# A change to a kernel

A Trainium2 kernel in Tile. Each change is traced through the code before it is run; then its result is given, and at the end why.

## The inputs

From the reference program:

~~~python
kernel_name = 'mk_adj_resnorm_d4_adj_512_45ee3c'
~~~

The reference program's inputs, by name, type and shape:

~~~text
x: float32 [2708, 512]
adj: float32 [2708, 2708]
L0_gnn_W: float32 [512, 512]
L0_gnn_b: float32 [512]
L1_gnn_W: float32 [512, 512]
L1_gnn_b: float32 [512]
L2_gnn_W_stack: float32 [2, 512, 1024]
L3_gnn_W: float32 [8, 512, 64]
L3_gnn_b: float32 [8, 64]
~~~

## The kernel

This version passes the check below. Parts that the changes do not touch are left out, as marked.

~~~python
from contextlib import ExitStack
import concourse.bass as bass
import concourse.tile as tile
from concourse import mybir
from concourse.masks import make_identity
from concourse._compat import with_exitstack
FP = mybir.dt.float32
FR = mybir.dt.float32r
BF = mybir.dt.bfloat16
I32 = mybir.dt.int32
U8 = mybir.dt.uint8
AF = mybir.ActivationFunctionType
ALU = mybir.AluOpType
AX = mybir.AxisListType
PSUM = bass.MemoryType.PSUM
DRAM = bass.MemoryType.DRAM
P = 128
N = 2708
D = 512
NB = 22
NP = NB * P
DC = D // P
BANK = 512
CH = [(0, 512), (512, 512), (1024, 512), (1536, 512), (2048, 384), (2432, 276)]
GROUPS = [(0, 4), (4, 8), (8, 12), (12, 16), (16, 19), (19, 22)]
GW = 256
NG = NP // GW
SW = 452
SCHUNKS = [(c, min(SW, N - c)) for c in range(0, N, SW)]
QUARTERS, QW = 4, P // 4
ONLY, REST = 2, 4
LISTS = QUARTERS * ONLY + REST
PAD = 16
FAR = 4096
PAGES, WIDES = 82, 11
TWO = 3
LISTED = (3, 4, 5)
WORD = 16
ROW = D + sum(-(-CH[k][1] // WORD) for k in LISTED)
LN_EPS = 1e-5
DEG_EPS = 1e-8
SLOPE = 0.01
def word_at(i, q):
    return D + (i * P - CH[LISTED[0]][0] + q * QW) // WORD
def rows_of(i):
    return min(P, N - i * P)
class Ordered:
    def __init__(self, tc):
        self.tc, self.last = tc, {}
        for name in ("tensor", "vector", "scalar", "gpsimd", "sync"):
            setattr(self, name, OrderedEngine(self, getattr(tc.nc, name)))
class OrderedEngine:
    def __init__(self, owner, engine):
        self.owner, self.engine = owner, engine
    def __getattr__(self, name):
        call = getattr(self.engine, name)
        def issue(*args, **kw):
            ins = call(*args, **kw)
            engine, last = ins.ins.engine, self.owner.last
            if engine in last:
                self.owner.tc.add_manual_dep(
                    ins.ins,
                    last[engine],
                    mybir.DependencyInfo(
                        mybir.DependencyClass.NoSync, mybir.DependencyReason.DATA
                    ),
                    reason="order of issue",
                )
            last[engine] = ins.ins.name
            return ins
        return issue
class Kernel:
    def __init__(self, ctx, tc, x_in, x_t, adj, adj_t, w0, b0, w1, b1, w2, w2_t, w3, b3, out):
# ... lines 74 to 79 left out
        const = ctx.enter_context(tc.tile_pool(name="const", bufs=1))
        self.small = ctx.enter_context(tc.tile_pool(name="small", bufs=4))
        scratch = ctx.enter_context(tc.tile_pool(name="scratch", bufs=1, space=DRAM))
        tile_ = lambda name, shape, dt: const.tile(shape, dt, tag=name, name=name)
# ... lines 84 to 100 left out
        self.saved = [
            [scratch.tile([P, D], FP, tag=f"x{s}_{i}", name=f"x{s}_{i}") for i in range(NB)]
            for s in range(2)
        ]
        self.rows3 = scratch.tile([NP, ROW], FP, tag="rows3", name="rows3")
        self.saved.append([self.rows3[i * P : (i + 1) * P, :D] for i in range(NB)])
        self.between = [
            scratch.tile([P, D], FP, tag=f"y_{i}", name=f"y_{i}") for i in range(NB)
        ]
        self.masks = [
            scratch.tile([P, NB, w], U8, tag=f"mask{k}", name=f"mask{k}")
            for k, (_, w) in enumerate(CH)
        ]
        self.turned = [
            [
                scratch.tile([P, DC, w], FP, tag=f"t{s}_{k}", name=f"t{s}_{k}")
                for k, (_, w) in enumerate(CH)
            ]
            for s in range(2)
# ... lines 120 to 166 left out
    def load_w(self, pool, src, width, name, bufs=1):
        w = pool.tile([P, DC, width], FP, tag="w", name=name, bufs=bufs)
        self.nc.gpsimd.dma_start(w, src.rearrange("(c p) f -> p c f", p=P))
        return w
    def rsqrt(self, dst, src, eps, nc=None):
        nc = nc or self.nc
        p, n = dst.shape
        v = self.small.tile([P, 4], FP, tag="rs_v", name="rs_v")[:p, :n]
        y = self.small.tile([P, 4], FP, tag="rs_y", name="rs_y")[:p, :n]
        t = self.small.tile([P, 4], FP, tag="rs_t", name="rs_t")[:p, :n]
# ... lines 177 to 183 left out
    def layernorm(self, dst, r, nc=None):
        nc = nc or self.nc
        p = r.shape[0]
        st = self.small.tile([P, 6], FP, tag="ln_st", name="ln_st")[:p]
        mv = self.small.tile([P, 2], FP, tag="ln_mv", name="ln_mv")[:p]
        rstd = self.small.tile([P, 1], FP, tag="ln_r", name="ln_r")[:p]
        nc.vector.bn_stats(st, r)
        nc.vector.bn_aggr(mv, st)
        self.rsqrt(rstd, mv[:, 1:2], LN_EPS, nc)
        nc.vector.tensor_scalar(dst, r, mv[:, 0:1], rstd, ALU.subtract, ALU.mult)
    def transposed(self, pool, src, name):
        ps = pool.tile([P, DC, P], FP, tag="tr", name=f"tr_{name}")
        for c in range(DC):
            self.nc.tensor.transpose(ps[:, c, :], src[:, bass.ts(c, P)], self.ident)
        return ps
    def times_w(self, pool, src, w, lo, name):
        ps = pool.tile([P, D], FP, tag="mm", name=f"mm_{name}")
        for c in range(DC):
            self.nc.tensor.matmul(
                ps, src[:, c, :], w[:, c, lo : lo + D], start=(c == 0), stop=(c == DC - 1)
            )
        return ps
    def attention(self, before, after):
        nc, tc, small = self.nc, self.tc, self.small
        with ExitStack() as ctx:
            pool = lambda name, bufs, **kw: ctx.enter_context(
                tc.tile_pool(name=name, bufs=bufs, **kw)
# ... lines 211 to 215 left out
            x = [gat.tile([P, D], FP, tag=f"x{i}", name=f"x{i}") for i in range(NB)]
            z = [gat.tile([P, D], FP, tag=f"z{i}", name=f"z{i}") for i in range(NB)]
            for i in range(NB):
                nc.gpsimd.dma_start(x[i], before[i])
            wst = gat.tile([P, DC, N], FP, tag="wst", name="wst")
            smat = [gat.tile([P, NP], FP, tag=f"s{k}", name=f"s{k}") for k in range(2)]
            for s in smat:
                nc.gpsimd.memset(s[:, N:], 0.0)
            def scores(i):
                s = smat[i % 2]
                mx = small.tile([P, len(SCHUNKS)], FP, tag="mx", name=f"mx{i}")
                ps = self.transposed(ps_tr, z[i], f"wh{i}")
                wht = turned.tile([P, DC, P], FP, tag="t", name=f"wht{i}")
                nc.vector.tensor_copy(wht, ps)
                for k, (c0, cw) in enumerate(SCHUNKS):
                    sp = ps_mm.tile([P, D], FP, tag="mm", name=f"sp{i}_{k}")
# ... lines 232 to 249 left out
            def softmax(i, mx):
                s = smat[i % 2]
                nmax = small.tile([P, 1], FP, tag="nmax", name=f"nmax{i}")
                den = small.tile([P, 1], FP, tag="den", name=f"den{i}")
                rden = small.tile([P, 1], FP, tag="rden", name=f"rden{i}")
# ... lines 255 to 257 left out
                for c0, cw in SCHUNKS:
                    a = adjp.tile([P, SW], FP, tag="a", name=f"gat_a{i}_{c0}")
# ... lines 260 to 262 left out
            def weigh(i):
                s = smat[i % 2]
                acc = ps_acc.tile([P, D], FP, tag="acc", name=f"acc2_{i}")
                groups = [list(range(c, min(c + 4, NB))) for c in range(0, NB, 4)]
                def turn_group(k):
                    ps = ps_tr.tile([P, 4, P], FP, tag="tr", name=f"etr{i}_{k}")
                    et = etp.tile([P, 4, P], FP, tag="et", name=f"et{i}_{k}")
                    n = len(groups[k])
                    for q, c in enumerate(groups[k]):
                        nc.tensor.transpose(ps[:, q, :], s[:, bass.ts(c, P)], self.ident)
                    if k % 2:
                        nc.vector.tensor_copy(et[:, :n, :], ps[:, :n, :])
                    else:
                        nc.scalar.copy(et[:, :n, :], ps[:, :n, :])
                    return et
                et = turn_group(0)
                for k, group in enumerate(groups):
                    ahead = turn_group(k + 1) if k + 1 < len(groups) else None
                    for q, c in enumerate(group):
                        nc.tensor.matmul(
                            acc, et[:, q, :], z[c], start=(c == 0), stop=(c == NB - 1)
# ... lines 284 to 286 left out
            def finish(i, acc, rden, last):
                r = rows.tile([P, D], FP, tag="row", name=f"r2_{i}")
                nc.vector.scalar_tensor_tensor(r, acc, rden, x[i], ALU.mult, ALU.add)
                if not last:
                    nc.vector.scalar_tensor_tensor(x[i], r, SLOPE, r, ALU.mult, ALU.max)
                    return
                first = rows.tile([P, D], FP, tag="before", name=f"xb{i}", bufs=2)
                nc.gpsimd.dma_start(first, before[i])
                nc.vector.scalar_tensor_tensor(r, r, SLOPE, r, ALU.mult, ALU.max)
                nc.vector.tensor_add(r, r, first)
                self.layernorm(x[i], r)
                nc.gpsimd.dma_start(after[i], x[i])
            for layer in range(2):
                w = self.load_w(wpool, self.w2[layer], 2 * D, f"w_2{layer}")
                for i in range(NB):
                    ps = self.transposed(ps_tr, x[i], f"x{i}")
                    xt = turned.tile([P, DC, P], FP, tag="t", name=f"xt{i}")
                    nc.scalar.copy(xt, ps)
                    ws = rows.tile([P, D], FP, tag="row", name=f"ws{i}")
# ... lines 306 to 319 left out
    def general(self):
        nc, tc, small = self.nc, self.tc, self.small
        ones, ones_b, rdeg, dis = self.ones[:, 0:1], self.ones_b[:, 0:1], self.rdeg, self.dis
        def layer(number, source, weights, scale, bias, epilogue):
            with ExitStack() as ctx:
                pool = lambda name, bufs, **kw: ctx.enter_context(
                    tc.tile_pool(name=name, bufs=bufs, **kw)
# ... lines 327 to 332 left out
                bt = zp.tile([P, D], FP, tag="bias", name=f"g_b{number}")
                nc.gpsimd.dma_start(bt, bias.partition_broadcast(P))
                x = [zp.tile([P, D], FP, tag=f"x{i}", name=f"g_x{i}") for i in range(NB)]
                z = [zp.tile([P, D], FP, tag=f"z{i}", name=f"g_z{i}") for i in range(NB)]
                for i in range(NB):
                    nc.gpsimd.dma_start(x[i], source[i])
                for i in range(NB):
                    xt = turned.tile([P, DC, P], FP, tag="t", name=f"g_xt{i}")
                    nc.scalar.copy(xt, self.transposed(ps_tr, x[i], f"g_x{i}"))
                    ps = self.times_w(ps_mm, xt, w, 0, f"g_z{i}")
                    if scale is None:
                        nc.scalar.copy(z[i], ps)
                    else:
                        nc.scalar.activation(z[i], ps, AF.Copy, scale=scale[:, i : i + 1])
                def count(g, at):
                    some = ap.tile([P, NB, GW], BF, tag="some", name=f"some{g}", bufs=1)
                    part = ap.tile([P, GW], FP, tag="part", name=f"part{g}")
# ... lines 350 to 353 left out
                    def rest():
                        for j in range(GW // P):
                            i = g * (GW // P) + j
                            ps = ps_mm.tile([P, 2], FP, tag="mm", name=f"deg{i}")
                            for c in range(NB):
                                nc.tensor.matmul(
                                    ps[:, 0:1],
                                    some[:, c, bass.ts(j, P)],
                                    ones_b,
                                    start=(c == 0),
                                    stop=(c == NB - 1),
                                )
                            nc.tensor.matmul(
                                ps[:, 1:2], part[:, bass.ts(j, P)], ones, start=True, stop=True
                            )
                            deg = small.tile([P, 2], FP, tag="deg", name=f"deg_sb{i}")
                            nc.vector.tensor_copy(deg, ps)
                            nc.vector.tensor_scalar_max(deg[:, 0:1], deg[:, 0:1], 1.0)
                            nc.vector.reciprocal(rdeg[:, i : i + 1], deg[:, 0:1])
                            self.rsqrt(dis[:, i : i + 1], deg[:, 1:2], DEG_EPS)
                    return rest
                for g in range(NG):
                    at = ap.tile([P, NB, GW], FP, tag="at", name=f"g_at{number}_{g}")
# ... lines 377 to 381 left out
                    for j in range(GW // P):
                        i = g * (GW // P) + j
                        acc = ps_acc.tile([P, D], FP, tag="acc", name=f"g_acc{number}_{i}")
# ... lines 385 to 394 left out
                        r = rows.tile([P, D], FP, tag="row", name=f"g_r{number}_{i}")
                        o = rows.tile([P, D], FP, tag="o", name=f"g_o{number}_{i}")
                        epilogue(i, acc, bt, x[i], z[i], r, o)
        def end0(i, acc, bt, x, z, r, o):
            nc.vector.tensor_add(r, acc, z)
            nc.vector.scalar_tensor_tensor(r, r, rdeg[:, i : i + 1], z, ALU.mult, ALU.add)
            nc.vector.tensor_add(r, r, bt)
            nc.vector.scalar_tensor_tensor(r, r, 0.0, x, ALU.max, ALU.add)
            self.layernorm(o, r)
            nc.gpsimd.dma_start(self.saved[0][i], o)
        def end1(i, acc, bt, x, z, r, o):
            nc.vector.scalar_tensor_tensor(r, acc, dis[:, i : i + 1], bt, ALU.mult, ALU.add)
            nc.vector.tensor_add(r, r, x)
            self.layernorm(o, r)
            nc.gpsimd.dma_start(self.saved[1][i], o)
        def end3(i, acc, bt, x, z, r, o):
            nc.vector.tensor_add(r, acc, bt)
            nc.vector.tensor_add(r, r, x)
            self.layernorm(o, r)
            n = rows_of(i)
            nc.gpsimd.dma_start(self.out[i * P : i * P + n, :], o[:n, :])
# ... lines 416 to 420 left out
    def other_weights(self):
        nc = self.nc
        with self.tc.tile_pool(name="ps_bad", bufs=1, space=PSUM) as ps_bad:
            total = self.small.tile([P, 1], FP, tag="bad_sum", name="bad_sum")
            nc.vector.tensor_reduce(total, self.bad, AX.X, ALU.add)
            ps = ps_bad.tile([P, 1], FP, tag="bad", name="bad_ps")
            nc.tensor.matmul(ps, self.ones, total, start=True, stop=True)
            flag = self.small.tile([P, 1], I32, tag="flag", name="flag")
            nc.vector.tensor_scalar_min(flag, ps, 1.0)
        return nc.values_load(flag[0:1, 0:1])
def blocks_of(k):
    c0, cw = CH[k]
    return [(c0 // P + q, q * P, min(P, cw - q * P)) for q in range(-(-cw // P))]
def lists_of(i):
    if rows_of(i) <= QW:
        return [[QUARTERS * ONLY]] + [[t] for t in range(ONLY)]
    rest = [[QUARTERS * ONLY + t] for t in range(REST)]
    return rest + [[q * ONLY + t for q in range(QUARTERS)] for t in range(ONLY)]
def cost(columns):
    return 4 * columns / 2400
class Layer:
    def __init__(self, number, source, weights, bias):
        self.number, self.source, self.weights, self.bias = number, source, weights, bias
        self.hi, self.lo = [None] * NB, [None] * NB
        self.rows = [None] * NB
        self.acc, self.ht, self.done, self.part = {}, {}, {}, {}
        self.begun = {}
        self.loaded = set()
class Run:
    def __init__(self, *layers):
        self.layers, self.before, self.phase = layers, None, 0
        self.seq = [
            (ly, k, g) for ly in layers for k in range(len(CH)) for g in range(len(GROUPS))
        ]
class Fast:
    def __init__(self, kernel):
        self.k, self.tc = kernel, kernel.tc
        self.nc = Ordered(kernel.tc)
    def page(self, name, dtype=FP, shape=(P, BANK)):
        return self.pages.tile(list(shape), dtype, tag="page", name=name)
    def wide(self, name, shape=(P, D + P)):
        return self.wides.tile(list(shape), FP, tag="wide", name=name)
    def bank(self, half, name, shape=(P, BANK)):
        return self.banks[half % 2].tile(list(shape), FP, tag="bank", name=name)
    def run(self):
        kernel, nc = self.k, self.nc
        with ExitStack() as ctx:
            pool = lambda name, bufs, **kw: ctx.enter_context(
                self.tc.tile_pool(name=name, bufs=bufs, reuse_waits="tile", **kw)
            )
            self.pages, self.wides = pool("pages", PAGES), pool("wides", WIDES)
            self.small, self.lists = pool("small_f", 4), pool("lists", 1)
            self.banks = [pool(f"banks{h}", 4, space=PSUM) for h in range(2)]
            given = [kernel.x_in[bass.ts(i, P), :] for i in range(NB)]
            l0 = Layer(0, given, kernel.w0, kernel.b0)
            l1 = Layer(1, kernel.saved[0], kernel.w1, kernel.b1)
            l3 = Layer(3, kernel.saved[2], kernel.w3, kernel.b3)
            self.attention = attention = Attention(self)
            self.jobs, self.due, self.other, self.beats = [], None, 1, 0
            run = Run(l0, l1)
            for t in range(len(run.seq)):
                self.step(run, t)
            attention.project(attention.layers[0], 0)
            for g in range(3):
                self.ends(run, g)
                if g == 1:
                    attention.project(attention.layers[0], 1)
            run = Run(l3)
            run.seq = [(l3, k, g) for k in range(TWO) for g in range(4)]
            run.seq += [(l3, k, g) for k in range(TWO) for g in (4, 5)]
            attention.run(self.early(run))
            for j in range(*GROUPS[5]):
                l3.rows[j] = attention.made[j]
            listed = Listed(self, l3)
            listed.run(self.rest(run, listed))
    def work(self, engine):
        while self.jobs:
            job = self.jobs[0][1]
            if self.due is None:
                self.due = next(job)
            if self.due != engine:
                return
            self.due = next(job, None)
            if self.due is not None:
                return
            self.jobs.pop(0)
    def beat(self):
        self.beats += 1
        if self.beats % 3 != 1:
            self.work(("DVE", "", "PE")[self.beats % 3])
    def packed(self, k):
        while self.jobs and self.jobs[0][0] <= k:
            self.work("PE")
            self.work("DVE")
    def early(self, run):
        seq = run.seq
        yield True
        self.load(*seq[0])
        self.load(*seq[1])
        yield True
        self.prepare(*seq[0])
        yield True
        for t in range(4 * TWO):
            ly, k, g = seq[t]
            if t < 2:
                self.attention.need(GROUPS[t + 2][1] - 1)
            self.load(*seq[t + 2])
            if t == 4:
                self.load_weights(ly)
            if t == 4 * TWO - 1:
                self.attention.need(GROUPS[4][1] - 1)
                for j in range(*GROUPS[4]):
                    ly.rows[j] = self.attention.made[j]
            self.prepare(*seq[t + 1])
            if g == 3:
                ly.begun[k] = []
            for n, j in enumerate(range(*GROUPS[g])):
                if t == 0:
                    self.multiply(ly, k, g, [j])
                else:
                    self.multiply(ly, k, g, ds=[n])
                self.attention.advance(2 * cost(CH[k][1]))
                if g == 3:
                    b = self.page(f"begun{k}_{n}")
                    self.nc.scalar.copy(b[:, : CH[k][1]], ly.acc[k][n][:, : CH[k][1]])
                    ly.begun[k].append(b)
                yield True
    def rest(self, run, listed):
        for t in range(4 * TWO, len(run.seq)):
            ly, k, g = run.seq[t]
            self.before_products(run, t)
            if g == 4:
                self.residual(ly, k)
            for d in range(DC):
                self.multiply(ly, k, g, ds=[d])
                listed.advance(3 * 2 * 0.226)
                if d % 2:
                    yield True
            if g == 4:
                continue
            self.biased(ly, k)
            self.evict(ly, k)
            yield True
            for i, n, ps in self.project_blocks(ly, k):
                listed.advance(DC * cost(D))
                listed.later(2.0, lambda a=(i, n, ps): listed.end(*a))
                yield True
    def layernorm(self, rows, scalar=False):
        nc, small = self.nc, self.small
        m = len(rows)
        mv = small.tile([P, DC, 2], FP, tag="mv", name="mv")
        if any(n < P for _, _, n in rows):
            nc.vector.memset(mv, 1.0)
        for q, (r, _, n) in enumerate(rows):
            st = small.tile([P, 6], FP, tag="st", name="st")
            nc.vector.bn_stats(st[:n], r[:n])
            nc.vector.bn_aggr(mv[:n, q, :], st[:n])
        y = small.tile([P, DC], FP, tag="y", name="y")[:, :m]
        self.rsqrt(y, mv[:, :m, 1], LN_EPS)
        if scalar:
            shift = small.tile([P, DC], FP, tag="ln_shift", name="ln_shift")[:, :m]
            nc.vector.scalar_tensor_tensor(shift, mv[:, :m, 0], -1.0, y, ALU.mult, ALU.mult)
            for q, (r, o, n) in enumerate(rows):
                nc.scalar.activation(
                    o[:n],
# ... lines 586 to 590 left out
            return
        for q, (r, o, n) in enumerate(rows):
            nc.vector.tensor_scalar(
                o[:n], r[:n], mv[:n, q, 0:1], y[:n, q : q + 1], ALU.subtract, ALU.mult
            )
    def few(self, half, name, n, columns, weights, moving):
        ps = self.bank(half, name)
        for c in range(DC):
            self.nc.tensor.matmul(
                ps[c * QW : c * QW + n, :columns], weights(c), moving(c), start=True, stop=True
            )
        return ps
    def total(self, dst, ps, n, columns):
        part = lambda c: ps[c * QW : c * QW + n, :columns]
        self.nc.vector.tensor_copy(dst, part(0))
        for c in range(1, DC):
            self.nc.vector.tensor_add(dst, dst, part(c))
    def rsqrt(self, dst, src, eps):
        nc, small = self.nc, self.small
        p, n = dst.shape
        y = small.tile([P, DC], FP, tag="rs_y", name="rs_y")[:p, :n]
        t = small.tile([P, DC], FP, tag="rs_t", name="rs_t")[:p, :n]
        v = small.tile([P, DC], FP, tag="rs_v", name="rs_v")[:p, :n]
# ... lines 614 to 620 left out
    def turn(self, rows, k, half, name, dst, queue):
        nc, cw = self.nc, CH[k][1]
        for c in range(DC):
            ps = self.bank(half, f"tr_{name}_{c}")
            for q, (r, n) in enumerate(rows):
                nc.tensor.transpose(
                    ps[:, q * P : q * P + n], r[:n, bass.ts(c, P)], self.k.ident[:n, :n]
                )
            t = self.page(f"{name}_{c}")
            nc.scalar.copy(t[:, :cw], ps[:, :cw])
            queue.dma_start(dst[:, c, :], t[:, :cw])
    def load_weights(self, ly):
        nc = self.nc
        ly.w = []
        for c in range(DC):
            w = self.page(f"w{ly.number}_{c}")
            nc.gpsimd.dma_start(w, ly.weights[bass.ts(c, P), :])
            ly.w.append(w)
        ly.bt = self.page(f"bias{ly.number}")
        nc.gpsimd.dma_start(ly.bt, ly.bias.partition_broadcast(P))
    def load_rows(self, ly, j):
        if ly.rows[j] is None:
            ly.rows[j] = self.page(f"x{ly.number}_{j}")
            queue = self.nc.sync if ly.number == 3 else self.nc.gpsimd
            queue.dma_start(ly.rows[j], ly.source[j])
    def halve(self, ly, j):
        nc = self.nc
        hi = self.page(f"xh{ly.number}_{j}", FR)
        lo = self.page(f"xl{ly.number}_{j}", FR)
        s = self.k.dis[:, j : j + 1] if ly.number == 1 else 1.0
        x = ly.rows[j]
        if j == NB - 1:
            x, s = self.fold(ly, x, s)
            hi, lo = hi[:, :P], lo[:, :P]
        nc.scalar.activation(hi, x, AF.Copy, scale=s)
        nc.vector.scalar_tensor_tensor(lo, x, s, hi.bitcast(FP), ALU.mult, ALU.subtract)
        ly.hi[j], ly.lo[j], ly.rows[j] = hi, lo, None
    def fold(self, ly, x, s):
        nc = self.nc
        f = self.page(f"fold{ly.number}")[:, :P]
        for d in range(DC):
            nc.scalar.copy(f[d * QW : (d + 1) * QW], x[:QW, bass.ts(d, P)])
        if ly.number == 1:
            t = self.small.tile([P, 1], FP, tag="dis_f", name="dis_f")
            for d in range(DC):
                nc.vector.tensor_copy(t[d * QW : (d + 1) * QW], s[:QW])
            s = t
        return f, s
    def load(self, ly, k, g):
# ... lines 670 to 672 left out
        ly.loaded.add((k, g))
        js = range(*GROUPS[g])
        if ly.number == 0:
            tiles = []
            for j in js:
                at = self.wide(f"at{ly.number}_{k}_{j}")
                tiles.append(at)
                if j < NB - 1:
                    self.nc.sync.dma_start(
# ... lines 682 to 695 left out
        if k == 0 and ly.number == 0:
            for j in range(*GROUPS[g]):
                self.load_rows(ly, j)
        if k == 0 and ly.number == 3 and g < 4:
            for j in range(*GROUPS[g]):
                self.load_rows(ly, j)
        if ly.number == 0 and g == 2:
# ... lines 703 to 706 left out
    def prepare(self, ly, k, g):
        nc, (c0, cw) = self.nc, CH[k]
        ats = ly.done.pop(("at", k, g), None)
        if ats is None:
            return
        ms = []
        for j, at in zip(range(*GROUPS[g]), ats):
            if k == 0:
                self.halve(ly, j)
            m = self.page(f"m{ly.number}_{k}_{j}", FR)
            nc.scalar.copy(m[:, :cw], at[:, :cw])
            ms.append(m)
        ly.done["m", k, g] = ms
        if ly.number == 0:
            self.examine(ly, k, g, ats)
        if ly.number == 1:
            at, (j0, j1) = ly.done.pop(("bytes", k, g)), GROUPS[g]
            feeds = self.k.feeds.rearrange("p i q j -> p j (i q)")
            i0, full = c0 // QW, cw // QW
            sets = [(j0, j1, P)] if j1 < NB else [(j0, j1 - 1, P), (j1 - 1, j1, QW)]
            if k in LISTED:
                self.words(k, ms, sets, feeds)
                return
            for q0, q1, n in ((0, full, QW), (full, -(-cw // QW), cw % QW)):
                for a, b, rows in sets if q0 < q1 else ():
                    v = at[:rows, a - j0 : b - j0, q0 * QW : q0 * QW + (q1 - q0) * n]
                    nc.vector.tensor_reduce(
                        feeds[:rows, a:b, i0 + q0 : i0 + q1],
                        v.rearrange("p j (q i) -> p j q i", i=n),
                        AX.X,
                        ALU.max,
                    )
# ... lines 739 to 777 left out
    def examine(self, ly, k, g, ats):
        nc, cw = self.nc, CH[k][1]
        b0 = GROUPS[g][0]
        if g == 0:
            ly.part[k] = self.page(f"part{k}", BF, (P, 2, BANK))
# ... lines 783 to 799 left out
                )
            nc.gpsimd.tensor_copy(at_b[:, q : q + m, :cw], some[:, :m, :cw])
            n = QW if b0 + q == NB - 1 else P
            p, t = ly.part[k][:n, :m, :cw], some[:n, :m, :cw]
            if b0 + q == 0:
                nc.vector.tensor_copy(p, t)
            else:
                nc.vector.tensor_add(p, p, t)
        nc.gpsimd.dma_start(
            self.k.masks[k][:, b0 : b0 + len(ats), :], at_b[:, : len(ats), :cw]
        )
    def multiply(self, ly, k, g, only=None, ds=range(DC)):
        nc, cw = self.nc, CH[k][1]
        blocks = only or range(*GROUPS[g])
        two = ly.number == 3 and k < TWO
        starts, stops = ((0, 16), (15, NB - 2)) if two else ((0,), (NB - 2,))
        if blocks[0] in starts and 0 in ds:
            half = 0 if two else k
            ly.acc[k] = [self.bank(half, f"acc{ly.number}_{k}_{d}") for d in range(DC)]
        ms = ly.done["m", k, g]
        if blocks[-1] == NB - 1:
            blocks = blocks[:-1]
            for x in (ly.hi, ly.lo) if 0 in ds else ():
                for d in range(DC):
                    few = slice(d * QW, (d + 1) * QW)
                    nc.tensor.matmul(
                        ly.acc[k][d][:, :cw],
                        x[NB - 1][few],
                        ms[-1][few, :cw],
                        start=False,
                        stop=False,
                    )
        todo = [(d, j) for d in ds for j in blocks]
        if k == 0 and g + 1 < len(GROUPS):
            todo.sort(key=lambda a: a[1])
        for d, j in todo:
            for x, first in ((ly.hi, True), (ly.lo, False)):
                nc.tensor.matmul(
                    ly.acc[k][d][:, :cw],
                    x[j][:, bass.ts(d, P)],
                    ms[j - GROUPS[g][0]][:, :cw],
                    start=(j in starts and first),
                    stop=(j in stops and not first),
                )
    def degrees(self, ly, k, g):
        nc, cw = self.nc, CH[k][1]
        i0, n = CH[k][0] // P, len(blocks_of(k))
        if g == len(GROUPS) - 2:
            ly.both = both = self.page(f"both{k}", BF)
            if cw % P:
# ... lines 850 to 866 left out
        cnt = self.small.tile([P, DC], FP, tag="cnt", name=f"cnt_sb{k}")[:, :n]
# ... lines 868 to 874 left out
    def evict(self, ly, k):
        nc, cw = self.nc, CH[k][1]
        ly.ht[k] = ht = []
        xt = ly.done.pop(("xt", k), None)
        for d in range(DC):
            t = self.page(f"ht{ly.number}_{k}_{d}")
            if xt:
                nc.vector.tensor_add(t[:, :cw], ly.acc[k][d][:, :cw], xt[d][:, :cw])
            elif k in ly.begun:
                nc.vector.tensor_add(t[:, :cw], ly.acc[k][d][:, :cw], ly.begun[k][d][:, :cw])
            elif d % 2:
                nc.vector.tensor_copy(t[:, :cw], ly.acc[k][d][:, :cw])
            else:
                nc.scalar.copy(t[:, :cw], ly.acc[k][d][:, :cw])
            ht.append(t)
        del ly.acc[k]
    def project(self, ly, k):
        return list(self.project_blocks(ly, k))
    def project_blocks(self, ly, k):
        half = 0 if ly.number == 3 else k
        for i, lo, n in blocks_of(k):
            yield i, n, self.times_w(ly, half, i, n, lambda c: ly.ht[k][c][:, lo : lo + n])
    def times_w(self, ly, half, i, n, columns):
        nc, name = self.nc, f"mm{ly.number}_{i}"
        if n <= QW:
            return self.few(half, name, n, D, columns, lambda c: ly.w[c])
        ps = self.bank(half, name)
        for c in range(DC):
            nc.tensor.matmul(ps[:n], columns(c), ly.w[c], start=(c == 0), stop=(c == DC - 1))
        return ps
    def residual(self, ly, k):
        for i, _, _ in blocks_of(k):
            self.residual_of(ly, i)
    def residual_of(self, ly, i):
        t = self.page(f"xres{ly.number}_{i}")
        (self.nc.sync if ly.number == 3 else self.nc.gpsimd).dma_start(t, ly.source[i])
        ly.done["xres", i] = t
    def biased(self, ly, k):
        for i, _, n in blocks_of(k):
            x = ly.done["xres", i]
            self.nc.vector.tensor_add(x[:n], x[:n], ly.bt[:n])
    def combine(self, ly, i, n, ps):
# ... lines 917 to 935 left out
        return x
    def finish(self, ly, k, parts, scalar=False):
        nc, out = self.nc, []
        for i, n, x in parts:
            o = self.page(f"o{ly.number}_{i}")
            if n < P and ly.number == 0:
                nc.vector.memset(o, 0.0)
            out.append((i, o, n))
        self.layernorm([(x, o, n) for (_, n, x), (_, o, _) in zip(parts, out)], scalar)
        for i, o, n in out:
# ... lines 946 to 951 left out
    def before_products(self, run, t):
        seq = run.seq
        ly, k, g = seq[t]
        if t == 0:
            mixing = self.attention.mix(0)
            next(mixing)
            self.load(*seq[0])
            self.load(*seq[1])
            self.k.constants(self.page)
            self.prepare(*seq[0])
        if t + 2 < len(seq):
            self.load(*seq[t + 2])
        if t == 1 and ly.number == 0:
            self.load_weights(ly)
        if ly.number == 0 and k == len(CH) - 1:
            if g < 4:
                for j in range(*GROUPS[g]):
                    self.load_rows(run.layers[1], j)
        if ly.number == 1 and k == 0 and g == 0:
            for j in range(*GROUPS[4]):
                self.load_rows(ly, j)
        if t + 1 < len(seq):
            self.prepare(*seq[t + 1])
        if ly.number == 0 and g == len(GROUPS) - 2:
            self.degrees(ly, k, g)
        if t == 0:
            for _ in mixing:
                pass
    def step(self, run, t):
        ly, k, g = run.seq[t]
        self.other = (k + 1) % 2
        self.before_products(run, t)
        if ly.number == 0 and (k, g) == (1, 0):
            self.attention.blank()
        if ly.number == 1 and k == len(CH) - 1 and g in (2, 3, 4):
            self.attention.begin(g - 2)
        self.multiply(ly, k, g)
        wide = CH[k][1] == BANK
        if run.before and run.phase in ((1, 3, 4, 5) if wide else (1, 5)):
            self.work("PE")
        if run.before:
            self.ends(run, run.phase)
            run.phase += 1
            if run.phase in ((3, 4, 5) if wide else (4,)):
                self.work("DVE")
        if g == (4 if ly.number == 3 and k < TWO else 3):
            self.residual(ly, k)
            if k == len(CH) - 1 and ly is not run.layers[-1]:
                self.load_weights(run.layers[1])
        if g == len(GROUPS) - 1:
            if ly.number == 3:
                self.biased(ly, k)
# ... lines 1004 to 1010 left out
            if ly.number == 1:
                self.jobs.append((k, self.index(k)))
                self.work("DVE")
    def ends(self, run, g):
        nc, (ly, k) = self.nc, run.before
# ... lines 1016 to 1029 left out
    def index(self, k):
        nc, kernel = self.nc, self.k
        i0, n, nq = CH[k][0] // P, len(blocks_of(k)), QUARTERS
        tile_ = lambda tag, shape, dt: self.lists.tile(shape, dt, tag=tag, name=f"{tag}{k}")
        one, four = [P, n, NB], [P, n, nq, NB]
        flat = lambda t: t.rearrange("p n q j -> p (n q) j")
        def running(f):
            m = f.shape[1]
            for e in range(5):
                to = ups[1 + e % 2][:, :m, :]
                nc.vector.tensor_add(
                    to[:, :, PAD:], f[:, :, PAD:], f[:, :, PAD - 2**e : PAD + NB - 2**e]
                )
                f = to
            return f
        def ranks(name, f, up):
            ps = self.bank(self.other, f"{name}{k}", [P, f.shape[1], NB])
            nc.tensor.matmul(ps, kernel.ones_b, up[:, :, PAD:], start=True, stop=False)
            nc.tensor.matmul(ps, kernel.since, f[:, :, PAD:], start=False, stop=True)
            return ps
        def over_quarters(to, a, b, f):
            nc.vector.tensor_add(a, f[:, :, 0, :], f[:, :, 1, :])
            nc.vector.tensor_add(b, f[:, :, 2, :], f[:, :, 3, :])
            nc.vector.tensor_add(to, a, b)
# ... lines 1054 to 1100 left out
        nc.vector.tensor_reduce(top, place_r, AX.X, ALU.max)
        for q, (i, _, _) in enumerate(blocks_of(k)):
            room = sum(t >= nq * ONLY for ts in lists_of(i) for t in ts) * P
            nc.vector.tensor_scalar(
# ... lines 1105 to 1138 left out
    def one_hot(self, s, row, which):
        nc, kernel = self.nc, self.k
        rows = []
        for j0 in range(0, NB, 8):
# ... lines 1143 to 1149 left out
            )
            rows.append(at_row)
        tile_ = lambda tag, w: self.lists.tile([P, NB, w], BF, tag=tag, name=f"{tag}{s}", bufs=2)
        hit, both = tile_("hit", LISTS), tile_("both", 2 * LISTS)
# ... lines 1154 to 1164 left out
class Chunk:
    def __init__(self, ly, k):
        self.ly, self.k, self.cw = ly, k, CH[k][1]
        self.name = f"{ly.number}_{k}"
        self.blocks = blocks_of(k)
        self.s, self.masks, self.ends = {}, {}, []
        self.softened = 0
        self.fetched, self.rden = [], None
        self.x, self.first = {}, {}
        self.to_weigh = []
        for q, (i, _, _) in enumerate(self.blocks):
            ts = lists_of(i)
            self.to_weigh += [(q, t, t is ts[0], t is ts[-1]) for t in ts]
        self.to_fetch = [(q, t) for q, ts, _, _ in self.to_weigh for t in ts]
        self.first_fetch = self.to_fetch[0]
class AttentionLayer:
    def __init__(self, number, pairs):
        self.number, self.pairs = number, pairs
        self.w, self.mixed, self.xt, self.wst = [], [], {}, {}
class Attention:
    AHEAD = WIDES - 1
    def __init__(self, fast):
# ... lines 1187 to 1189 left out
        self.scratch = self.k.ctx.enter_context(
            tc.tile_pool(name="pairs", bufs=1, space=DRAM)
        )
        self.pairs = [
            [
                self.scratch.tile([2, NP, D + 2 * P], FP, tag=f"p{a}{b}", name=f"pairs{a}{b}")
# ... lines 1196 to 1199 left out
        self.mixed = self.scratch.tile([DC, P, D], FP, tag="mixed", name="mixed")
        self.layers = [AttentionLayer(a, self.pairs[a]) for a in range(2)]
        self.clock, self.fetch_free, self.pending = 0.0, 0.0, []
    def blank(self):
        blank = [self.page(f"blank{e}") for e in range(2)]
        self.k.bits(self.page)
        for e, t in enumerate(blank):
            self.nc.gpsimd.memset(t, 0.0)
            for pairs in (p for ly in self.pairs for p in ly):
                for r in range(2):
                    c = e * D
                    w = min(D, D + 2 * P - c)
                    self.nc.sync.dma_start(pairs[r, N:, c : c + w], t[: NP - N, :w])
        m = P - QW
        self.nc.sync.dma_start(self.k.rows3[NP - m :, D:], blank[0][:m, : ROW - D])
    def begin(self, step):
        if step == 0:
            self.load_w(self.layers[0])
        else:
            self.load_xt(self.layers[0], step - 1)
            if step == 2:
                self.load_xt(self.layers[0], 2)
    def mix(self, a):
# ... lines 1223 to 1236 left out
        for m in range(DC):
# ... lines 1238 to 1241 left out
            else:
                self.layers[a].mixed.append(t)
    def load_w(self, ly):
        for c in range(DC):
            t = self.page(f"w2_{ly.number}_{c}")
            self.nc.sync.dma_start(t, self.k.w2[ly.number, bass.ts(c, P), :D])
            ly.w.append(t)
            if ly.number == 0:
                t = self.page(f"mixed_{c}")
                self.nc.sync.dma_start(t, self.mixed[c])
                ly.mixed.append(t)
    def load_xt(self, ly, k):
        if k >= len(CH) or k in ly.xt:
            return
        ly.xt[k] = xt = []
        for c in range(DC):
            t = self.page(f"xt2_{ly.number}_{k}_{c}")
            self.nc.sync.dma_start(
                t[:, : CH[k][1]], self.k.turned[ly.number][k][:, c, :]
            )
            xt.append(t)
    def project(self, ly, k):
        for _ in self.project_steps(ly, k):
            self.f.beat()
    def project_steps(self, ly, k):
        nc, a, cw = self.nc, ly.number, CH[k][1]
        xt = ly.xt[k]
        ly.wst[k] = []
        for m in range(DC):
# ... lines 1271 to 1280 left out
            nc.scalar.copy(t[:, :cw], ps[:, :cw])
            ly.wst[k].append(t)
            self.advance(DC * cost(cw))
            yield True
# ... lines 1285 to 1310 left out
    def load_moving(self, ch):
        ch.xt = []
        for c in range(DC):
            t = self.page(f"xs{ch.name}_{c}")
            self.nc.sync.dma_start(
                t[:, : ch.cw], self.k.turned[ch.ly.number][ch.k][:, c, :]
            )
            ch.xt.append(t)
    def scores(self, ch, j):
        nc, n, cw = self.nc, rows_of(j), ch.cw
# ... lines 1321 to 1343 left out
    def greatest(self, ch, j):
        n, cw, s = rows_of(j), ch.cw, ch.s[j]
        if j == 1:
            ch.top = self.page(f"top{ch.name}")
            self.nc.vector.tensor_max(ch.top[:, :cw], ch.s[0][:, :cw], s[:, :cw])
        elif j > 1:
            self.nc.vector.tensor_max(ch.top[:n, :cw], ch.top[:n, :cw], s[:n, :cw])
    def shift_rows(self, ch):
        nc = self.nc
        ps = self.bank(1, f"tr_top{ch.name}", (P, DC, P))
        for q, (_, lo, n) in enumerate(ch.blocks):
            nc.tensor.transpose(ps[:n, q, :], ch.top[:, lo : lo + n], self.k.ident)
        mx = self.f.small.tile([P, DC], FP, tag="mx", name=f"mx{ch.name}")
# ... lines 1357 to 1363 left out
    def parts(self, ch):
        full = ch.cw // P
        return [p for p in ((0, full, P), (full, len(ch.blocks), ch.cw % P)) if p[0] < p[1]]
    def shift_columns(self, ch):
        nc = self.nc
        ps = self.bank(1, f"tr_mx{ch.name}")
        for q, (_, lo, n) in enumerate(ch.blocks):
            nc.tensor.transpose(ps[:, lo : lo + n], ch.wide[:n, q, :], self.k.ident[:n, :n])
        ch.shift = self.page(f"shift{ch.name}")
        nc.scalar.copy(ch.shift[:, : ch.cw], ps[:, : ch.cw])
    def load_masks(self, ch):
        for j0, j1 in GROUPS:
            a = self.page(f"a{ch.name}_{j0}", U8, (P, DC, BANK))
            self.nc.sync.dma_start(
                a[:, : j1 - j0, : ch.cw], self.k.masks[ch.k][:, j0:j1, :]
            )
            for j in range(j0, j1):
                ch.masks[j] = a[:, j - j0, :]
# ... lines 1382 to 1418 left out
    def divisor(self, ch):
# ... lines 1420 to 1429 left out
        ch.rden = self.f.small.tile([P, DC], FP, tag="rden", name=f"rden{ch.name}")
# ... lines 1431 to 1455 left out
    def fetch_ahead(self):
        count = sum(len(c.fetched) for c in self.chunks)
        for c in self.chunks:
            while c.to_fetch:
                if c.softened <= NB or count >= self.AHEAD:
                    return
                self.fetch(c)
                count += 1
    def advance(self, us):
        self.clock += us
        while self.pending and self.pending[0][0] <= self.clock:
            self.pending.pop(0)[1]()
    def later(self, us, what):
        self.pending.append((self.clock + us, what))
        self.pending.sort(key=lambda a: a[0])
    def weigh(self, wait=False):
        nc = self.nc
        self.fetch_ahead()
# ... lines 1474 to 1476 left out
        q, ts, first, last = ch.to_weigh[0]
# ... lines 1478 to 1531 left out
    def run(self, next_layer):
        f = self.f
        f.other = 1
        chunks = [[Chunk(ly, k) for k in range(len(CH))] for ly in self.layers]
        for k in range(2, len(CH)):
            self.load_xt(self.layers[0], k)
            self.load_xt(self.layers[0], k + 1)
            if k == len(CH) - 1:
                self.load_moving(chunks[0][0])
            for _ in self.project_steps(self.layers[0], k):
                f.beat()
        for ly in self.layers:
            fill = self.second(chunks[1][0]) if ly.number == 0 else next_layer
            self.layer(ly, chunks[ly.number], fill)
# ... lines 1546 to 1580 left out
        last = chunks[-1]
# ... lines 1582 to 1600 left out
    def need(self, i):
        while i not in self.made:
            if not self.weigh(True):
                self.pending.pop(0)[1]()
    def until(self, clock, fill):
        while self.clock < clock:
            if not self.weigh() and not next(fill, False):
                return
    def second(self, first):
        ly = self.layers[1]
# ... lines 1611 to 1626 left out
class Listed:
    AHEAD = WIDES - 1
    def __init__(self, fast, ly):
        self.f, self.k, self.nc, self.ly = fast, fast.k, fast.nc, ly
        blocks = [b for k in LISTED for b in blocks_of(k)]
        self.to_weigh = []
        for i, _, n in [blocks[-1], *blocks[:-1]]:
            ts = lists_of(i)
            self.to_weigh += [(i, n, t, t is ts[0], t is ts[-1]) for t in ts]
        self.to_fetch = [(i, t) for i, _, ts, _, _ in self.to_weigh for t in ts]
        self.fetched, self.pending = [], []
        self.clock, self.free = 0.0, 3.0
        self.done = []
    def advance(self, us):
        self.clock += us
        while self.pending and self.pending[0][0] <= self.clock:
            self.pending.pop(0)[1]()
    def later(self, us, what):
        self.pending.append((self.clock + us, what))
        self.pending.sort(key=lambda a: a[0])
    def fetch_ahead(self):
        while self.to_fetch and len(self.fetched) < self.AHEAD:
            i, t = self.to_fetch.pop(0)
            g = self.f.wide(f"g3_{i}_{t}")
            self.nc.gpsimd.indirect_dma_start(
                out=g[:, :ROW],
                out_offset=None,
                in_=self.k.rows3,
                in_offset=bass.IndirectOffsetOnAxis(ap=self.k.givers[:, i, t : t + 1], axis=0),
            )
            self.free = max(self.free, self.clock) + 1.25
            self.fetched.append((g, self.free + 5))
    def weigh(self, wait=False):
# ... lines 1660 to 1663 left out
        i, n, ts, first, last = self.to_weigh[0]
# ... lines 1665 to 1677 left out
        tile_ = lambda tag, dt: f.lists.tile(
# ... lines 1679 to 1709 left out
        def turn():
            ps = f.bank(1, f"tr3_{i}", (P, DC, P))
            for c in range(DC):
                nc.tensor.transpose(
                    ps[:, c, :n], r[:n, bass.ts(c, P)], self.k.ident[:n, :n]
                )
            t = f.page(f"turned3_{i}", FP, (P, DC, P))
            nc.scalar.copy(t[:, :, :n], ps[:, :, :n])
            self.advance(0.45)
            self.later(1.2, lambda: self.project(i, n, t))
        self.later(1.2, turn)
    def project(self, i, n, t):
        f, x = self.f, self.ly.done["xres", i]
        ps = f.times_w(self.ly, 1, i, n, lambda c: t[:, c, :n])
        self.nc.vector.tensor_add(x[:n], x[:n], self.ly.bt[:n])
        self.advance((1 if n <= QW else DC) * cost(D))
        self.later(2.0, lambda: self.end(i, n, ps))
    def end(self, i, n, ps):
        f = self.f
        self.done.append((i, n, f.combine(self.ly, i, n, ps)))
        if len(self.done) > 1 or not self.to_weigh:
            f.finish(self.ly, None, self.done, True)
            self.done = []
    def run(self, products):
        while True:
            if self.weigh() or next(products, False):
                continue
            if self.pending:
                self.advance(self.pending[0][0] - self.clock)
            elif not self.weigh(True):
                return
# ... lines 1741 to 1764 left out
):
# ... lines 1766 to 1786 left out
    for name, a in given.items():
        a = np.ascontiguousarray(a)
        arrays[f"in_{name}"] = a
        args.append(
            nc.dram_tensor(
# ... lines 1792 to 1794 left out
    args.append(nc.dram_tensor("out", (N, D), FP, kind="ExternalOutput").ap())
# ... lines 1796 to 1800 left out
~~~

## The check

Each version is built for the chip and then run in the instruction-level simulator with its race detector on. The run must end, and the outputs must be finite and agree with the reference within bounds. A version can fail by a data race, a semaphore race, a deadlock, NaN or inf, wrong values, a read of memory that it has not written, or a refusal by the build. The simulator fills memory that was never written with NaN and refuses most reads of bytes that still belong to an earlier tile. Tile gives a tile its slot at its first write; tiles of one tag take their slots in the order in which the code first writes them, while other ready work may be reordered; a deadlock over slots is found when the kernel is built.

## Change 1, to the kernel above

~~~diff
--- before.py
+++ after.py
@@ -487,7 +487,9 @@
                     attention.project(attention.layers[0], 1)
             run = Run(l3)
             run.seq = [(l3, k, g) for k in range(TWO) for g in range(4)]
-            run.seq += [(l3, k, g) for k in range(TWO) for g in (4, 5)]
+            run.seq.append((l3, TWO - 1, 4))
+            run.early = len(run.seq)
+            run.seq += [(l3, k, g) for k in range(TWO) for g in (4, 5) if g == 5 or k < TWO - 1]
             attention.run(self.early(run))
             for j in range(*GROUPS[5]):
                 l3.rows[j] = attention.made[j]
@@ -520,7 +522,7 @@
         yield True
         self.prepare(*seq[0])
         yield True
-        for t in range(4 * TWO):
+        for t in range(run.early):
             ly, k, g = seq[t]
             if t < 2:
                 self.attention.need(GROUPS[t + 2][1] - 1)
@@ -532,25 +534,24 @@
                 for j in range(*GROUPS[4]):
                     ly.rows[j] = self.attention.made[j]
             self.prepare(*seq[t + 1])
-            if g == 3:
+            last = g == (4 if k == TWO - 1 else 3)
+            if last:
                 ly.begun[k] = []
-            for n, j in enumerate(range(*GROUPS[g])):
+            for n in range(DC):
                 if t == 0:
-                    self.multiply(ly, k, g, [j])
+                    self.multiply(ly, k, g, [n])
                 else:
                     self.multiply(ly, k, g, ds=[n])
                 self.attention.advance(2 * cost(CH[k][1]))
-                if g == 3:
+                if last:
                     b = self.page(f"begun{k}_{n}")
                     self.nc.scalar.copy(b[:, : CH[k][1]], ly.acc[k][n][:, : CH[k][1]])
                     ly.begun[k].append(b)
                 yield True
     def rest(self, run, listed):
-        for t in range(4 * TWO, len(run.seq)):
+        for t in range(run.early, len(run.seq)):
             ly, k, g = run.seq[t]
             self.before_products(run, t)
-            if g == 4:
-                self.residual(ly, k)
             for d in range(DC):
                 self.multiply(ly, k, g, ds=[d])
                 listed.advance(3 * 2 * 0.226)
@@ -558,6 +559,7 @@
                     yield True
             if g == 4:
                 continue
+            self.residual(ly, k)
             self.biased(ly, k)
             self.evict(ly, k)
             yield True
@@ -812,7 +814,8 @@
         nc, cw = self.nc, CH[k][1]
         blocks = only or range(*GROUPS[g])
         two = ly.number == 3 and k < TWO
-        starts, stops = ((0, 16), (15, NB - 2)) if two else ((0,), (NB - 2,))
+        b = GROUPS[4 if k == TWO - 1 else 3][1]
+        starts, stops = ((0, b), (b - 1, NB - 2)) if two else ((0,), (NB - 2,))
         if blocks[0] in starts and 0 in ds:
             half = 0 if two else k
             ly.acc[k] = [self.bank(half, f"acc{ly.number}_{k}_{d}") for d in range(DC)]
@@ -826,9 +829,10 @@
                         ly.acc[k][d][:, :cw],
                         x[NB - 1][few],
                         ms[-1][few, :cw],
-                        start=False,
+                        start=(blocks[0] in starts and x is ly.hi),
                         stop=False,
                     )
+            starts = ()
         todo = [(d, j) for d in ds for j in blocks]
         if k == 0 and g + 1 < len(GROUPS):
             todo.sort(key=lambda a: a[1])
~~~

### Trace

1. Hunks in order.
- `run`: `(2, 4)` is appended after the twelve early steps, `run.early = 13`, and the tail becomes (0,4), (0,5), (1,4), (1,5), (2,5).
- `early`: 13 trips; `last` is g == 4 for k = 2 and g == 3 otherwise; the inner loop is `range(DC)`. Touches `begun` pages, `hi`/`lo`, `m` pages and `acc[2]`.
- `rest`: starts at 13; `residual` moves from g == 4 to after the g == 5 products. Touches `xres` pages and the sync queue.
- `multiply`: `b` is 19 for k = 2 and 16 otherwise; the folded block's matmul may carry `start`; `starts = ()` follows. Touches the four banks of `banks[0]`.

2. Sequence. Old and new both have 18 entries: 12 + 1 + 5. `self.early(run)` is called after `run.early` is set, and the `Run` class shown has no conflicting `early`. At t = 12, `seq[t + 2]` is (0,5) and `seq[t + 1]` is (0,4); both exist.

3. Does (2,4) multiply with halves that are still `None`? `prepare` halves only under `if k == 0`, so `prepare(2, 4)` at t = 11 makes only m pages for 16..18. At t = 11 `ly.rows[16..18]` receive `attention.made`, after `need(18)`. At t = 12, `self.prepare(*seq[13])` is (0,4), so `halve` sets hi and lo for 16, 17 and 18 before `multiply(2, 4)`. The halves therefore exist. Group (2,4) is loaded at t = 10 and (0,4) at t = 11, each before its `prepare`.

4. Inner loop. Groups 0..3 have four blocks, so `range(DC)` matches the old enumeration; at t = 0, `[n]` equals `[j]`, as group 0 starts at 0. Group 4 has only three blocks, and the old enumeration would have missed d = 3; `range(DC)` covers n = 0..3.

5. Accumulation for k = 2. At t = 8, block 0 allocates `acc[2]` and starts it. Groups 1..3 accumulate; block 15 no longer stops because `stops` is (18, 20). In group 4, `blocks[0]` is 16, not in (0, 19), so no new banks are made. Block 18's lo stops each d, and the scalar copy into `begun2_n` follows for that d. For k = 0 and 1 the numbers remain (0, 16) and (15, 20), with copies at g == 3. Each k has exactly four `begun` pages, and `evict` adds them through `elif k in ly.begun`.

6. Group (2,5), d = 0. `blocks[0]` is 19, in (0, 19), so four fresh banks are taken. `blocks` becomes 19, 20. The folded hi matmul for each d has start True; the lo one has False. `starts = ()` lies within the same `if`, so block 19 accumulates. For ds = [1], [2], [3] the fold is skipped by `if 0 in ds`, but the enclosing `if` still empties `starts`, so block 19 does not restart banks 1..3. Block 20 lo stops.

The starting matmul has K = 32 and output 128 × 512, so it covers the whole bank in all quadrants. By the Trainium skill's PSUM page, a `first_mm` matmul clears the bits over the whole bank and the quadrants written, then overwrites; nothing stale survives. Hi and lo for one d use the same row strip, and different d use different banks, so no two folded matmuls of different row tiles write one bank.

For (0,5) and (1,5), 19 is not in (0, 16), so the fold accumulates onto groups started at 16. For layers 0 and 1, `starts` is (0,), so start is False there and clearing it changes nothing.

7. Can the new early fold writes deadlock on banks? `banks[0]` has four slots. After (1,5), `project_blocks` makes four `ps` tiles for blocks 4..7. Each trip advances 4 × 0.853 = 3.41, then schedules `end` 2.0 later. Blocks 4, 5 and 6 thus have their `end` emitted by the following trip; block 7's may be pending. In the old order, the next k's banks were taken one d at a time and `end` was emitted after d = 1. Now the folded hi matmuls write all four banks before any advance, so d = 3 may need block 7's bank before its reader is emitted.

8. Following that wait: after d = 0 the clock is +1.356 and after d = 1 +2.71, so block 7's `end` is emitted there at the latest. Its reader is on another engine and depends on block 7's product, issued on PE before the fold. What could stand before it on that engine and need a PE product behind the stalled fold? A listed `project` popped in between issues only `tensor_add(x, x, bt)`, and its own `end` is due 2.0 after a time not earlier than block 7's scheduling, hence later. A listed `turn` puts only transposes and a scalar copy behind the fold. A listed `end` already due reads a product issued before the fold, and `finish(..., True)` does its final writes on ScalarE. `combine` is partly left out; its printed use takes `ps` and returns the row. Manual dependencies are per engine only, so the reader can be placed while PE waits. The printed lines give a stall, not a cycle.

9. Banks in `early`. `acc[2]` holds the four banks one step longer, through t = 12. The attention calls printed use `self.bank(1, ...)`; some are left out. `acc[0]` is held likewise across four steps with attention interleaved. The (0,4) banks then wait for the `begun2` scalar copies, already emitted.

10. Pages, limit 82. At the old t = 11, hi/lo for 0..18 (38), m (4 + 3), begun up to 12 and weights with bias 5 gave 62, beside attention's pages. New t = 11: 32 + 3 made + 7 + 8 + 5 = 55. New t = 12: hi/lo of 0..15 have had their last read at t = 11, while m(2,4) and m(0,4) add 6. Counted even without those releases it is 38 + 6 + 12 + 5 = 61. The peak does not rise.

11. `residual` moved. In `rest`, at g == 5, `self.residual(ly, k)` stands directly before `self.biased(ly, k)`, which reads `ly.done["xres", i]`; `project_blocks` and `end` come after. The DMA source is `saved[2]`, as before, and Tile makes the add wait for the landing. Only time is lost. `rows[19..21]` are set before `listed.run`, and `prepare(0, 5)` occurs in `before_products` at t = 13, after that.

12. Left out: most of `Attention.layer`, which drives the four extra `early` yields, and `combine`, `load` and `weigh` in part. No printed line makes them depend on the old count of steps.

13. Weighing. Numerics close: starts, stops, halves and `begun` all match the moved group. The riskiest new access is the folded hi matmul of (2,5) at d = 3, taking a fourth bank before block 7's reader is emitted; it closes through `listed.advance(3 * 2 * 0.226)` emitting that reader on an engine that does not wait for the fold. The forecast is a pass, with slot deadlock as the remaining risk.

Verdict before the run: it passes the check (chance of passing: 77 in 100).

### Result

The version passed the check. It also gave the right result on a Trainium2 chip.

## Why change 1 passed

A near version read memory that it had not written, or went out of bounds:

~~~text
RuntimeError: Attempt to read data for psum tensor acc3_2_0_17280 (id: 676) accessed memory that's potentially conflicting with
  - mm3_4_16985 (line 464, id: 667)
~~~

From that version to this one:

~~~diff
--- before.py
+++ after.py
@@ -830,7 +830,8 @@
                         x[NB - 1][few],
                         ms[-1][few, :cw],
-                        start=False,
+                        start=(blocks[0] in starts and x is ly.hi),
                         stop=False,
                     )
+            starts = ()
         todo = [(d, j) for d in ds for j in blocks]
         if k == 0 and g + 1 < len(GROUPS):
~~~

The easiest place to break was group (2,5). There `multiply` takes four fresh banks because `blocks[0]` is 19 and `starts` holds 19, and the first writer of each bank is the folded block's matmul, issued before block 19's products. In this version that matmul carries `start=(blocks[0] in starts and x is ly.hi)`, so the hi product overwrites its bank, and `starts = ()` keeps block 19 from starting the bank again and discarding the folded term.

The near version has `start=False` there and lacks `starts = ()`. Its first matmul into the new bank is then an accumulation onto bytes of the slot's former tile. The message names this pair: a read for `acc3_2_0_17280` meets `mm3_4_16985`, block 4's projection, from the same `banks[0]`, tag "bank". The read is the accumulating matmul's own, as the lines that differ show.

The rule comes from the checker, which refuses a read of bytes of an earlier tile, and from the Trainium skill's PSUM page: a matmul without `first_mm` adds where the written bit is set. For (0,5) and (1,5), 19 is not in (0, 16); those banks were started by block 16, so the fold rightly adds.

The trace in hindsight. Step 6 decided it and closed the risk that the near version shows: the hi fold starts each fresh bank, and the emptied `starts` spares it.
Step 10's sum "32 + 3 made + 7 + 8 + 5 = 55" holds for the pages that it lists, but it omits attention's pages, as it says, and whatever tiles `load` takes for layer 3, whose lines are left out.
Its claim "The peak does not rise" therefore rests on left-out lines; so do step 8's `combine` and steps 9 and 12. The pass settles the doubts over bank and page deadlock for this build.

To carry over. When a change moves where a PSUM accumulation group begins, find the first matmul of that group actually issued into each fresh bank, special-case blocks included, and check that it alone of the group carries `start`.
